# A change to a kernel

A Trainium2 kernel in raw Bass. Each change is traced through the code before it is run; then its result is given, and at the end why.

## The inputs

The reference program's inputs, by name, type and shape:

~~~text
x: float32 [16, 64, 256]
ctx_2048: float32 [16, 64, 256]
L0_ffn_Wg: float32 [8, 256]
L0_ffn_W1: float32 [8, 176, 256]
L0_ffn_W2: float32 [8, 176, 256]
L0_ffn_W3: float32 [8, 256, 176]
L1_xattn_Wq: float32 [256, 256]
L1_xattn_bq: float32 [256]
L1_xattn_Wk: float32 [256, 256]
L1_xattn_bk: float32 [256]
L1_xattn_Wv: float32 [256, 256]
L1_xattn_bv: float32 [256]
L1_xattn_Wo: float32 [256, 256]
L1_xattn_bo: float32 [256]
L1_ffn_ln_w: float32 [256]
L1_ffn_ff_ln_w: float32 [256]
L1_ffn_wq: float32 [256, 2048]
L1_ffn_wk: float32 [256, 512]
L1_ffn_wv: float32 [256, 512]
L1_ffn_wo: float32 [2048, 256]
L1_ffn_gate_w: float32 [256, 8]
L1_ffn_w1: float32 [8, 256, 896]
L1_ffn_w3: float32 [8, 256, 896]
L1_ffn_w2: float32 [8, 896, 256]
~~~

## The kernel

This version passes the check below. Parts that the changes do not touch are left out, as marked.

~~~python
import math
from contextlib import ExitStack
import numpy as np
import concourse.bass as bass
from concourse import mybir
F32 = mybir.dt.float32
F32R = mybir.dt.float32r
U32 = mybir.dt.uint32
I32 = mybir.dt.int32
ALU = mybir.AluOpType
ACT = mybir.ActivationFunctionType
AX_X = mybir.AxisListType.X
P = 128
B, S, D = 16, 64, 256
T = B * S
NT = T // P
KC = D // P
E = 8
# ... lines 19 to 21 left out
GW = 2 * H0
NG0 = HID0 // GW
NH = 16
HDC = D // NH
HD = 128
KV = 4
# ... lines 28 to 35 left out
ROW = D + 1
LN_EPS = 1e-5
# ... lines 38 to 47 left out
def after(eng, sem, count):
    if count > 0:
        eng.wait_ge(sem, count)
def build(nc, x, ctx_a, w_b, wg_b, w_c, b_c, rows_c, w_qkv, w_o, gate_d, w_f, consts, out):
# ... lines 52 to 57 left out
    with ExitStack() as stack:
        def sb(name, shape, dt=F32):
            return stack.enter_context(nc.sbuf_tensor(name, shape, dt))
        def sem(name):
            return stack.enter_context(nc.semaphore(name))
        p0 = stack.enter_context(nc.psum_tensor("p0", [P, 512], F32))
        p1 = stack.enter_context(nc.psum_tensor("p1", [P, 512], F32))
        psc = stack.enter_context(nc.psum_tensor("psc", [P, 1024], F32))
# ... lines 66 to 69 left out
        bank = [p0[:, :], p1[:, :], psc[:, 0:512], psc[:, 512:1024], p4[:, :], p5[:, :], p6[:, :], p7[:, :]]
# ... lines 71 to 79 left out
        with ExitStack() as plain:
            tensors = {n: plain.enter_context(nc.sbuf_tensor(n, s, F32)) for n, s in shapes.items()}
        halves = {n: sb(n + "_halves", s, F32R) for n, s in shapes.items()}
        WM, WQ, R1, R2, aT, xT, xTl = tensors.values()
        def half(v):
            return bass.AP(halves[v.tensor.name], v.offset, v.ap)
        def half_value(v):
            return half(v).bitcast(F32)
        cst = sb("cst", [P, NCONST])
        X = sb("X", [P, NT * D])
        XP = sb("XP", [P, NT * D])
# ... lines 91 to 94 left out
        xn = sb("xn", [P, 2, D])
        vs = sb("vs", [P, 2, KV * HD])
        e_sb = sb("e_sb", [P, NH * S])
        bd = sb("bd", [P, 2, NH * P])
# ... lines 99 to 102 left out
        ss = sb("ss", [P, 2, 1])
        ms = sb("ms", [P, 2, 1])
        rms = sb("rms", [P, 2, 1])
        mx = sb("mx", [P, NH])
# ... lines 107 to 111 left out
        dif = sb("dif", [P, 1])
        th = sb("th", [P, 1])
# ... lines 114 to 117 left out
        gtmp = sb("gtmp", [P, E])
# ... lines 119 to 130 left out
        def c(name, parts=slice(0, P)):
            a, b = CONST[name]
            return cst[parts, a:b]
        ident = c("ident")
        tile = lambda buf, t: buf[:, t * D:(t + 1) * D]
        bv_row, bo_row, lnw_row, ffw_row = (rows[:, i * D:(i + 1) * D] for i in range(4))
        wb_high, wb_low = WM[:, 0:WB], WM[:, WB:2 * WB]
        w12_b = [v[:, 0:KC * 2 * HID0].rearrange("p (k n) -> p k n", k=KC) for v in (wb_high, wb_low)]
        w3_b = [v[:, KC * 2 * HID0:].rearrange("p (c n) -> p c n", c=NC0) for v in (wb_high, wb_low)]
        wc = R1[:, 0:4 * KC * D].rearrange("p (w k n) -> p w k n", w=4, k=KC)
        n_q = KC * (NH + 2 * KV) * HD
# ... lines 142 to 147 stand in the diff
        sg = R1[:, 0:2048].rearrange("p (q b n) -> p q b n", q=2, b=2)
        xz = R1[:, 2048:3072].rearrange("p (q b n) -> p q b n", q=2, b=2)
        act_b = R1[:, 2048:4864].rearrange("p (q n) -> p q n", q=2)
        actT_b = R1[:, 4864:7680].rearrange("p (q n) -> p q n", q=2)
        actTl_b = [aT[:, 0:NC0 * P], R2[:, 0:NC0 * P]]
        silu_b = R1[:, 7680:8384].rearrange("p (q n) -> p q n", q=2)
        kbd = R2[:, 0:2048].rearrange("p (c b n) -> p c b n", c=KC, b=2)
        qkT = R2[:, 2048:3072].rearrange("p (q w n) -> p q w n", q=2, w=2)
        cx = R2[:, 3072:3328]
        cxT = R2[:, 3328:3584]
# ... lines 158 to 160 left out
        qr = R1[:, 2048:4608]
        qT = R1[:, 4608:7168]
# ... lines 163 to 169 stand in the diff
        actT_f = R1[:, 4228:4228 + 3 * FF].rearrange("p (q n) -> p q n", q=3)
        silu_f = R1[:, 6916:6916 + 2 * HF].rearrange("p (q n) -> p q n", q=2)
        ys = R1[:, 7812:7812 + 3 * D].rearrange("p (q n) -> p q n", q=3)
        yk = WQ[:, 0:NT * 2 * D].rearrange("p (t k n) -> p t k n", t=NT, k=2)
        in_cst, in_wg, in_wc, in_rows, in_wq, in_wo, in_gd, in_wf = (
            sem(n) for n in "in_cst in_wg in_wc in_rows in_wq in_wo in_gd in_wf".split())
        in_wb = [sem("in_wb0"), sem("in_wb1")]
# ... lines 177 to 183 stand in the diff
        a_sc, a_sig, a_out = (sem(n) for n in "a_sc a_sig a_out".split())
        t_x, c_x, c_xl = sem("t_x"), sem("c_x"), sem("c_xl")
        b_lg, b_log, b_th, b_gate, b_h, b_silu, b_mul, b_t, b_tA, b_tD, b_y, b_dif = (
# ... lines 187 to 194 stand in the diff
        e_ss, e_ms, e_rms, e_h2, e_h2k, e_base, e_T, e_Tc, e_lg, e_dif, e_th, e_sel, e_rank, e_pos = (
            sem(n) for n in ("e_ss e_ms e_rms e_h2 e_h2k e_base e_T e_Tc e_lg e_dif e_th e_sel "
                             "e_rank e_pos").split())
        e_sent = [sem("e_sent0"), sem("e_sent1")]
        e_tot, tables = sem("e_tot"), sem("tables")
        f_in = [sem(f"f_in{i}") for i in range(3)]
        f_w = [sem(f"f_w{i}") for i in range(3)]
        f_sent = [sem(f"f_sent{i}") for i in range(3)]
        f_t, f_tc, f_h, f_silu, f_mul, f_T, f_Tc, f_y, f_ys, f_left, f_ids = (
            sem(n) for n in "f_t f_tc f_h f_silu f_mul f_T f_Tc f_y f_ys f_left f_ids".split())
        g_in = [sem(f"g_in{t}") for t in range(NT)]
        g_sum, g_out = sem("g_sum"), sem("g_out")
# ... lines 207 to 209 left out
        def at(j, per=1, g=0):
            return per * (j + LEAD) + g + 1
        def attn_bank(m, u):
            return bank[((7, 6, 5, 6) if m < NT else (4, 5, 7, 6))[u]]
        block = stack.enter_context(nc.Block())
        @block.sync
        def _(sp):
            for t in range(NT):
                sp.dma_start(tile(X, t), x_rows[t * P:(t + 1) * P, :]).then_inc(in_x[min(t, 2)], 16)
# ... lines 219 to 273 left out
        def _(pe):
# ... lines 275 to 306 left out
            def turn_x(m, dst, guard):
                pe.wait_ge(normed, NT + m + 1)
                after(pe, *guard)
                for k in range(KC):
                    mm = pe.transpose(dst[:, k * P:(k + 1) * P], xn[:, m % 2, k * P:(k + 1) * P], ident)
                mm.then_inc(t_x, 1)
            def b_gates(t):
                pe.wait_ge(c_xl, t + 1)
                for k in range(KC):
                    for i, x_ in enumerate(x_halves(t, k)):
                        mm = pe.matmul(bank[5][:, D:D + E], half_value(x_), wg[:, k * E:(k + 1) * E],
                                       start=(k == 0 and i == 0), stop=(k == KC - 1 and i == 1))
# ... lines 319 to 324 stand in the diff
                    o = w * HID0 + g * GW
                    products(bank[2 * w + g % 2][:, 0:GW],
                             [(x_halves(t, k), [v[:, k, o:o + GW] for v in w12_b]) for k in range(KC)]).then_inc(b_h, 1)
            def b_turn(t, u):
                chunks = range(4 * u, min(4 * u + 4, NC0))
                pe.wait_ge(b_mul, NG0 * t + u + 2)
# ... lines 331 to 335 left out
            def b_down(t):
                pe.wait_ge(b_tD, 3 * t + 3)
                pe.wait_ge(wb_lo, 6)
                after(pe, res, NT + t)
                halves = (actT_b[:, t % 2, :], actTl_b[t % 2])
                products(bank[4][:, 0:D], [([v[:, ch * P:(ch + 1) * P] for v in halves], [v[:, ch, :] for v in w3_b])
# ... lines 342 to 348 stand in the diff
                main = 0 <= t1 < NT
                if main:
                    b_hidden(t1, 0)
                if t2 >= 0:
# ... lines 353 to 364 stand in the diff
                if main:
                    b_hidden(t1, 3)
                    b_turn(t1, 1)
            def turn_attn(m, u, guard):
                pe.wait_ge(s_nv, m + 1)
                pe.wait_ge(s_ng, m + 1)
# ... lines 371 to 375 left out
                mm.then_inc(s_t, 1)
            def c_project(t):
# ... lines 378 to 390 left out
                mm.then_inc(c_v, 1)
# ... lines 392 to 418 left out
            def c_outs(t):
# ... lines 420 to 423 left out
                mm.then_inc(c_wo, 1)
            pe.wait_ge(in_wc, 32)
            pe.wait_ge(res, 2 * NT)
            turn_x(NT, bank[0], (c_vc, 0))
            for s in range(NT + 3):
                t0, t1, t2, t3 = s, s - 1, s - 2, s - 3
                attn = 0 <= t2 < NT
# ... lines 431 to 443 left out
                if attn:
                    turn_attn(t2, 2, [(res, 2 * NT + t3 + 1)])
                    turn_attn(t2, 3, [(s_cD, 2 * t2 + 1)])
                    c_values(t2)
            def d_project(t, g):
                m = 2 * NT + t
# ... lines 450 to 456 stand in the diff
            def d_turn(t, g):
                pe.wait_ge(d_radd, 5 * t + g + 1)
                after(pe, *((c_xl, NT + t + 1), (e_Tc, t - 2), (d_qc, 5 * t + 1), (d_qc, 5 * t + 2),
                            (d_qc, 5 * t + 3))[g])
                if g < 2:
                    after(pe, (s_cD, s_cA)[g], 2 * (NT + t - 1))
                for i in range(4):
                    mm = pe.transpose(bank[6 + g % 2][:, i * P:(i + 1) * P],
                                      qr[:, g * 512 + i * P:g * 512 + (i + 1) * P], ident)
# ... lines 466 to 478 stand in the diff
                pe.wait_ge(d_vc, t + 1)
                for kv in range(KV):
# ... lines 481 to 495 stand in the diff
            def e_turn(t, guard):
                pe.wait_ge(e_h2, t + 1)
                after(pe, d_oD, guard)
                for k in range(KC):
                    mm = pe.transpose(bank[7][:, k * P:(k + 1) * P], h2r[:, t % 2, 0, k * P:(k + 1) * P], ident)
# ... lines 501 to 514 left out
            pe.wait_ge(res, 3 * NT)
            for s in range(NT + 4):
                t0, t1, t2, t3, t4 = s, s - 1, s - 2, s - 3, s - 4
                main, attn = 0 <= t1 < NT, 0 <= t2 < NT
                for g in range(6):
                    if main:
# ... lines 521 to 527 stand in the diff
                    turn_attn(NT + t2, 1, [(d_oD, 4 * t2), (e_pos, t2 - 1)])
                if main:
                    d_turn(t1, 4)
                if attn:
                    turn_attn(NT + t2, 2, [(d_qc, min(5 * t1 + 4, 5 * NT)), (e_Tc, t2 - 1)])
                    turn_attn(NT + t2, 3, [(d_qc, min(5 * t1 + 5, 5 * NT))])
                if main:
# ... lines 535 to 547 stand in the diff
            pe.wait_ge(d_oD, 4 * NT)
            pe.matmul(bank[4][:, 8:8 + E], c("ones"), cum[:, NT, :], start=True, stop=True).then_inc(e_tot, 1)
# ... lines 550 to 616 left out
        def _(act):
            def split_b(i):
                act.wait_ge(in_wb[i * PIECE_B // (KC * 2 * HID0)], 16)
                v = slice(i * PIECE_B, (i + 1) * PIECE_B)
                nc.scalar.copy(half(wb_high[:, v]), wb_low[:, v]).then_inc(wb_hi, 1)
            for t in range(NT):
                for b in range(2):
                    act.wait_ge(a_sc, 2 * t + b + 1)
                    after(act, a_out, 2 * (t - 2) + b + 1)
                    nc.scalar.activation(sg[:, t % 2, b, :], bank[2 * (t % 2) + b], ACT.Sigmoid,
                                         scale=1.0 / math.sqrt(S)).then_inc(a_sig, 1)
# ... lines 628 to 641 left out
            def b_copy(t, u):
# ... lines 643 to 645 left out
                nc.scalar.copy(half(actT_b[:, t % 2, 4 * u * P:4 * u * P + n]), bank[6 + u % 2][:, 0:n]).then_inc(b_tA, 1)
            for s in range(NT + 2):
# ... lines 648 to 660 left out
                if t0 < NT:
                    act.wait_ge(b_dif, t0 + 1)
                    nc.scalar.activation(th[:, :], dif[:, :], ACT.Tanh, scale=0.5).then_inc(b_th, 1)
# ... lines 664 to 666 left out
            def exps(m, scale):
                act.wait_ge(s_sub, m + 1)
                nc.scalar.activation(e_sb[:, :], e_sb[:, :], ACT.Exp, scale=scale).then_inc(s_exp, 1)
# ... lines 670 to 676 stand in the diff
                after(act, c_sc, t - 1)
                after(act, c_kbd, 4 * (t - 1))
                for w in (1, 0):
                    for n in range(KC):
# ... lines 681 to 686 stand in the diff
                attn = 0 <= t2 < NT
                if t3 >= 0:
                    act.wait_ge(c_ct, t3 + 1)
                    after(act, c_wo, t3)
                    nc.scalar.copy(cxT, bank[5][:, 0:D]).then_inc(c_ctc, 1)
# ... lines 692 to 699 left out
                if attn:
                    copy_attn(t2, 2, (c_av, t2))
# ... lines 702 to 723 stand in the diff
                if main:
                    for g in range(4):
# ... lines 726 to 742 stand in the diff
                        after(act, d_wo, t2)
                        nc.scalar.copy(half(oT[0][:, kv * 512:(kv + 1) * 512]), attn_bank(NT, kv)).then_inc(d_oA, 1)
                if 0 <= t3 < NT:
                    act.wait_ge(e_h2, t3 + 1)
                    nc.scalar.copy(h2r[:, t3 % 2, 1, 0:D], h2r[:, t3 % 2, 0, 0:D]).then_inc(e_h2k, 1)
                    act.wait_ge(e_T, t3 + 1)
                    after(act, e_lg, t3)
                    nc.scalar.copy(h2T, bank[7][:, 0:D]).then_inc(e_Tc, 1)
# ... lines 751 to 754 left out
                if attn:
                    act.wait_ge(d_xp, t2 + 1)
# ... lines 757 to 765 stand in the diff
                nc.scalar.copy(hsT[:, u, :], bank[5][:, 0:D]).then_inc(f_tc, 1)
# ... lines 767 to 770 left out
            def f_copy(j, u, n):
# ... lines 772 to 774 left out
                nc.scalar.copy(actT_f[:, u, o:o + w], bank[6 + n][:, 0:w]).then_inc(f_Tc, 1)
# ... lines 776 to 793 left out
        def _(dve):
            links = [0]
            def link(ins):
                links[0] += 1
                ins.then_inc(chain, 1)
                dve.wait_ge(chain, links[0])
            def norm_stats(n):
                t, q = n % NT, n % 2
                if n < NT:
                    dve.wait_ge(in_x[min(t, 2)], 16 if t < 2 else 16 * (NT - 2))
                else:
                    dve.wait_ge(res, n - NT + 1)
                after(dve, g_ve, n - 1)
                link(nc.vector.bn_stats(stat[:, q, :], tile(X, t)))
                nc.vector.bn_aggr(mv[:, q, :], stat[:, q, :]).then_inc(stats, 1)
            def norm_apply(n, dst, done):
                t, q = n % NT, n % 2
                dve.wait_ge(g_rstd, n + 1)
                dve.wait_ge(stats, n + 1)
                nc.vector.tensor_scalar(dst, tile(X, t), mv[:, q, 0:1], rstd[:, q, :],
                                        ALU.subtract, ALU.mult).then_inc(done, 1)
            def norm_halves(n):
# ... lines 816 to 822 left out
                ins.then_inc(normed, 1)
            def split_b(i):
                dve.wait_ge(wb_hi, i + 1)
                v = slice(i * PIECE_B, (i + 1) * PIECE_B)
                nc.vector.tensor_tensor(half(wb_low[:, v]), wb_low[:, v], half_value(wb_high[:, v]),
                                        ALU.subtract).then_inc(wb_lo, 1)
            link(nc.vector.memset(xz, 0.0))
            norm_stats(0)
            norm_halves(0)
# ... lines 832 to 838 stand in the diff
                    after(dve, a_sc, 2 * s)
                    norm_halves(s + 1)
                if s + 2 < NT:
                    norm_stats(s + 2)
                if s >= 1:
# ... lines 844 to 853 stand in the diff
                link(nc.vector.max(top[:, :], logits))
                ins = nc.vector.max_index(topi[:, :], top[:, :], logits)
                if read is not None:
# ... lines 857 to 860 left out
                nc.vector.tensor_tensor(dif[:, :], top[:, 1:2], top[:, 0:1], ALU.subtract).then_inc(dif_done, 1)
# ... lines 862 to 873 left out
            def b_muls(t, g):
                n = NG0 * t + g
                dve.wait_ge(b_silu, n + 1)
                dve.wait_ge(b_h, 2 * n + 2)
                after(dve, b_t, 3 * (t - 1))
                for i in range(2):
                    e = 2 * g + i
                    ins = nc.vector.scalar_tensor_tensor(
                        out=act_b[:, t % 2, e * H0:(e + 1) * H0], in0=silu_b[:, g % 2, i * H0:(i + 1) * H0],
                        scalar=gates[:, t % 2, e:e + 1], in1=bank[2 + g % 2][:, i * H0:(i + 1) * H0],
                        op0=ALU.mult, op1=ALU.mult)
                ins.then_inc(b_mul, 1)
            def low_x(m, src, free):
                dve.wait_ge(c_x, m + 1)
                after(dve, *free)
                nc.vector.tensor_tensor(half(xTl[:, m % 2, :]), src[:, 0:D], half_value(xT[:, m % 2, :]), ALU.subtract).then_inc(c_xl, 1)
            def b_low(t, u):
# ... lines 891 to 893 left out
                nc.vector.tensor_tensor(half(actTl_b[t % 2][:, v]), bank[6 + u % 2][:, 0:v.stop - v.start],
                                        half_value(actT_b[:, t % 2, v]), ALU.subtract).then_inc(b_tD, 1)
            for s in range(NT + 2):
                t0, t1, t2 = s, s - 1, s - 2
                main = 0 <= t1 < NT
                if t0 < NT:
# ... lines 900 to 941 stand in the diff
                after(dve, s_ng, m)
# ... lines 943 to 948 stand in the diff
                dve.wait_ge(s_t, 4 * m + u + 1)
# ... lines 950 to 955 stand in the diff
                t0, t1, t2, t3 = s, s - 1, s - 2, s - 3
                attn = 0 <= t2 < NT
                if t0 + 1 < NT:
# ... lines 959 to 969 stand in the diff
                if t0 < NT:
# ... lines 971 to 987 stand in the diff
                n = 5 * t + g
                dve.wait_ge(d_pj, 6 * t + g + 1)
                after(dve, d_radd, n - 1)
                src = heads(bank[g % 2])
                cos, sin = (c(w).rearrange("p (o n) -> p o n", o=1).to_broadcast([P, 4, HD])
                            for w in ("cos", "sin"))
                nc.vector.tensor_tensor(ra[:, g % 2, :].rearrange("p (h n) -> p h n", h=4),
                                        bank[g % 2].rearrange("p (h n) -> p h n", h=4), cos, ALU.mult)
                rbv = heads(rb[:, g % 2, :])
                for part in range(2):
                    a, b = CONST["sin"]
                    sn = cst[:, a + part * (HD // 2):a + (part + 1) * (HD // 2)].rearrange(
                        "p (o n) -> p o n", o=1).to_broadcast([P, 4, HD // 2])
                    ins = nc.vector.tensor_tensor(rbv[:, :, part, :], src[:, :, 1 - part, :], sn, ALU.mult)
                ins.then_inc(d_rope, 1)
            def route(t):
                prob = pr[:, 2 * t:2 * t + 2]
                top_two(bank[5][:, 0:E], e_lg, None, e_dif, gtmp[:, 0:1], e_th, t, prob)
                link(nc.vector.tensor_scalar(hot[:, t, 0, :], c("iota_e"), topf[:, 0:1], None, ALU.is_equal))
                link(nc.vector.tensor_scalar(hot[:, t, 1, :], c("iota_e"), topf[:, 1:2], None, ALU.is_equal))
                link(nc.vector.tensor_tensor(msel[:, t, :], hot[:, t, 0, :], hot[:, t, 1, :], ALU.add))
                nc.vector.tensor_tensor(cum[:, t + 1, :], cum[:, t, :], msel[:, t, :], ALU.add).then_inc(e_sel, 1)
# ... lines 1010 to 1018 left out
            def low_x2(t):
                dve.wait_ge(c_x, 2 * NT + t + 1)
                after(dve, d_pj, 6 * (t - 1))
                nc.vector.tensor_tensor(half(xTl[:, t % 2, :]), bank[6][:, 0:D], half_value(xT[:, t % 2, :]),
                                        ALU.subtract).then_inc(c_xl, 1)
            def slot_rows_of(t):
                dve.wait_ge(d_xp, t + 1)
                dve.wait_ge(e_rms, t + 1)
                after(dve, e_sent[t % 2], 32 * (t // 2))
# ... lines 1028 to 1030 left out
                nc.vector.scalar_tensor_tensor(out=h2r[:, t % 2, 0, 0:D], in0=tile(XP, t),
                                               scalar=th[:, :], in1=ffw_row, op0=ALU.mult, op1=ALU.mult).then_inc(e_h2, 1)
# ... lines 1033 to 1046 stand in the diff
                    for g in range(2, 4):
                        rope(t1, g)
# ... lines 1049 to 1069 stand in the diff
                        after(dve, d_wo, t2)
# ... lines 1071 to 1086 stand in the diff
            link(nc.vector.tensor_copy(tl[:, :], tot_i[:, :]))
            link(nc.vector.tensor_scalar(tl[:, :], tl[:, :], 1.0, None, ALU.max))
            link(nc.vector.tensor_tensor_scan(cinc[:, :], c("ones")[:, 0:E], tl[:, :], 0.0, ALU.mult, ALU.add))
            b24 = lambda v: v.rearrange("p (n o) -> p n o", o=1).to_broadcast([P, 24, E])
            b8 = lambda v: v.rearrange("p (o n) -> p o n", o=1).to_broadcast([P, 24, E])
# ... lines 1092 to 1137 left out
            dve.wait_ge(e_base, NT)
            for t in range(NT):
# ... lines 1140 to 1142 left out
                nc.vector.scalar_tensor_tensor(out=tile(X, t), in0=yk[:, t, 1, :], scalar=pr[:, 2 * t + 1:2 * t + 2],
                                               in1=tile(X, t), op0=ALU.mult, op1=ALU.add).then_inc(g_sum, 1)
        @block.gpsimd
        def _(pool):
            for s_, per in F_PER:
                pool.sem_inc(s_, per * LEAD)
            exponent = minus_half[:, :]
            nc.gpsimd.memset(exponent, -0.5).then_inc(halved, 1)
            pool.wait_ge(halved, 1)
            def inv_sqrt(src, scale, tmp, tmp_done, count, dst, done):
                nc.gpsimd.tensor_scalar(tmp, src, scale, LN_EPS, ALU.mult, ALU.add).then_inc(tmp_done, 1)
                pool.wait_ge(tmp_done, count)
                nc.gpsimd.tensor_tensor(dst, tmp, exponent, ALU.pow).then_inc(done, 1)
            def norm(n, last):
                q = n % 2
                pool.wait_ge(stats, n + 1)
                after(pool, *last)
# ... lines 1160 to 1165 stand in the diff
                pool.wait_ge(s_rs, m + 1)
                after(pool, s_t, 4 * (m - 1))
                v = bd[S:P, m % 2, :].rearrange("p (h k) -> p h k", h=NH)[:, :, S:P]
                e_v = e_sb[S:P, :].rearrange("p (h k) -> p h k", h=NH)
                r = rsum[S:P, :].rearrange("p (h o) -> p h o", o=1).to_broadcast([S, NH, S])
                nc.gpsimd.tensor_tensor(v, e_v, r, ALU.mult).then_inc(s_ng, 1)
                pool.wait_ge(s_ng, m + 1)
# ... lines 1173 to 1175 left out
            for s in range(NT + 1):
# ... lines 1177 to 1179 left out
                if t0 < NT:
                    after(pool, c_sc, t0)
                    for k in range(KC):
                        pool.wait_ge(c_qkc, 4 * t0 + 1 + k)
                        for b in range(2):
                            kT = qkT[:, t0 % 2, 1, k * P + S * b:k * P + S * b + S]
                            nc.gpsimd.tensor_tensor(
                                kbd[:, k, b, :].rearrange("p (h n) -> p h n", h=8),
                                kT.rearrange("p (o n) -> p o n", o=1).to_broadcast([P, 8, S]), hm,
# ... lines 1189 to 1198 stand in the diff
                        pool.wait_ge(d_rope, 5 * t1 + g + 1)
                        after(pool, d_T, 5 * (t1 - 1) + g + 1)
                        nc.gpsimd.tensor_tensor(qr[:, g * 512:(g + 1) * 512], ra[:, g % 2, :], rb[:, g % 2, :],
                                                ALU.add).then_inc(d_radd, 1)
                        if g == 1 and t0 < NT:
# ... lines 1204 to 1222 stand in the diff
                    pool.wait_ge(filled, 16 * E * (T // P))
                    for k in range(2):
# ... lines 1225 to 1230 stand in the diff
                pool.wait_ge(f_ids, at(j))
            def send(j, u):
# ... lines 1233 to 1312 left out
~~~

## The check

Each version is built for the chip and then run in the instruction-level simulator with its race detector on. The run must end, and the outputs must be finite and agree with the reference within bounds. A version can fail by a data race, a semaphore race, a deadlock, NaN or inf, wrong values, a read of memory that it has not written, or a refusal by the build. The simulator fills memory that was never written with NaN and refuses most reads of bytes that still belong to an earlier tile.

## Change 1, to the kernel above

~~~diff
--- before.py
+++ after.py
@@ -142,6 +142,9 @@
         n_o = NH * D
         wq_high, wq_low = WQ[:, :], WM[:, 0:n_q]
         wo_low, wo_high = WM[:, n_q:n_q + n_o], WM[:, n_q + n_o:n_q + 2 * n_o]
+        sq_junk = WM[:, n_q + 2 * n_o:n_q + 2 * n_o + D]
+        n_m = n_q + 2 * n_o + D
+        ident_h, causal_h = WM[:, n_m:n_m + P], WM[:, n_m + P:n_m + P + S]
         wqkv = [v.rearrange("p (k n) -> p k n", k=KC) for v in (wq_high, wq_low)]
         wo_d = [v.rearrange("p (h n) -> p h n", h=NH) for v in (wo_high, wo_low)]
         ctxb = WQ[:, 0:NT * 2 * D].rearrange("p (t n) -> p t n", t=NT)
@@ -163,7 +166,6 @@
         oT = [R1[:, 7168:9216], R2[:, 1536:3584]]
         h2T = R1[:, 9216:9472]
         h2r = R2[:, 0:4 * ROW].rearrange("p (q k n) -> p q k n", q=2, k=2)
-        sq_junk = R2[:, 4 * ROW:4 * ROW + D]
         hs = R1[:, 0:3 * ROW].rearrange("p (q n) -> p q n", q=3)
         hsT = R1[:, 772:772 + 3 * D].rearrange("p (q n) -> p q n", q=3)
         act_f = R1[:, 1540:1540 + 3 * FF].rearrange("p (q n) -> p q n", q=3)
@@ -177,7 +179,7 @@
         wb_hi, wb_lo, wq_hi, wq_lo, wo_hi, wo_lo = (sem(n) for n in "wb_hi wb_lo wq_hi wq_lo wo_hi wo_lo".split())
         in_x = [sem("in_x0"), sem("in_x1"), sem("in_x_rest")]
         in_ctx = [sem(f"in_ctx{t}") for t in range(NT)]
-        filled, halved = sem("filled"), sem("halved")
+        filled, halved, zeroed, masked = sem("filled"), sem("halved"), sem("zeroed"), sem("masked")
         chain = sem("v_chain")
         stats, g_ve, g_rstd, normed = (sem(n) for n in "stats g_ve g_rstd normed".split())
         res = sem("res")
@@ -187,8 +189,8 @@
             sem(n) for n in "b_lg b_log b_th b_gate b_h b_silu b_mul b_t b_tA b_tD b_y b_dif".split())
         c_qk, c_qkc, c_v, c_vc, c_kbd, c_sc, c_av, c_cx, c_ct, c_ctc, c_wo = (
             sem(n) for n in "c_qk c_qkc c_v c_vc c_kbd c_sc c_av c_cx c_ct c_ctc c_wo".split())
-        s_free, s_sub, s_exp, s_rs, s_nv, s_ng, s_t, s_cA, s_cD = (
-            sem(n) for n in "s_free s_sub s_exp s_rs s_nv s_ng s_t s_cA s_cD".split())
+        s_sub, s_exp, s_rs, s_nv, s_ng, s_t, s_cA, s_cD = (
+            sem(n) for n in "s_sub s_exp s_rs s_nv s_ng s_t s_cA s_cD".split())
         d_z, d_ss, d_ms, d_rms, d_pj, d_rope, d_radd, d_vc, d_T, d_qc, d_sc, d_av, d_oA, d_oD, d_wo, d_xp = (
             sem(n) for n in ("d_z d_ss d_ms d_rms d_pj d_rope d_radd d_vc d_T d_qc d_sc d_av d_oA "
                              "d_oD d_wo d_xp").split())
@@ -319,6 +321,7 @@
                 mm.then_inc(b_lg, 1)
             def b_hidden(t, g):
                 pe.wait_ge(c_xl, t + 1)
+                pe.wait_ge(wb_lo, 4)
                 n = NG0 * t + g
                 for w, free in ((0, b_silu), (1, b_mul)):
                     after(pe, free, n - 1)
@@ -342,7 +345,6 @@
                                            for ch in range(NC0)]).then_inc(b_y, 1)
             pe.wait_ge(in_cst, 16)
             pe.wait_ge(in_wg, 16)
-            pe.wait_ge(wb_lo, 4)
             pe.wait_ge(res, NT)
             for s in range(NT + 2):
                 t0, t1, t2 = s, s - 1, s - 2
@@ -353,12 +355,13 @@
                     b_turn(t2, 2)
                 if main:
                     b_hidden(t1, 1)
+                if t0 < NT:
+                    turn_x(t0, bank[5], (b_log, t0))
+                if main:
+                    b_hidden(t1, 2)
                 if t2 >= 0:
                     b_down(t2)
-                if t0 < NT:
-                    turn_x(t0, bank[5], (b_log, t0))
-                if main:
-                    b_hidden(t1, 2)
+                if main:
                     b_turn(t1, 0)
                 if t0 < NT:
                     b_gates(t0)
@@ -450,7 +453,7 @@
                 if g == 0:
                     pe.wait_ge(c_xl, NT + t + 1)
                     pe.wait_ge(wq_lo, 12)
-                after(pe, *((d_xp, t - 1), (d_vc, t), (d_rope, 5 * t + 1), (d_rope, 5 * t + 2),
+                after(pe, *((d_rope, 5 * t), (d_xp, t - 1), (d_rope, 5 * t + 1), (d_rope, 5 * t + 2),
                             (d_rope, 5 * t + 3), (d_rope, 5 * t + 4))[g])
                 products(bank[g % 2], [(x_halves(m, k), [v[:, k, g * 512:(g + 1) * 512] for v in wqkv])
                                        for k in range(KC)]).then_inc(d_pj, 1)
@@ -466,13 +469,19 @@
                 mm.then_inc(d_T, 1)
             def d_scores(t):
                 pe.wait_ge(d_qc, 5 * t + 5)
-                after(pe, *((s_free, t) if t else (s_sub, NT)))
+                pe.wait_ge(s_sub, NT + t)
+                pe.wait_ge(masked, 2)
+                causal = half(causal_h).rearrange("p (o k) -> p o k", o=1).to_broadcast([P, NH // 2, S])
+                for i in range(2):
+                    pe.matmul(psc[:, i * 512:(i + 1) * 512].rearrange("p (h k) -> p h k", h=NH // 2),
+                              half(ident_h), causal, start=True, stop=False)
                 for h in range(NH):
                     kv = NH + h // (NH // KV)
                     for b in range(2):
                         mm = pe.matmul(psc[S * b:S * b + S, h * S:(h + 1) * S],
                                        qT[:, h * P + S * b:h * P + S * b + S],
-                                       qT[:, kv * P + S * b:kv * P + S * b + S], start=True, stop=True)
+                                       qT[:, kv * P + S * b:kv * P + S * b + S],
+                                       start=False, stop=(h % 8 == 7))
                 mm.then_inc(d_sc, 1)
             def d_values(t):
                 m = NT + t
@@ -481,15 +490,15 @@
                     after(pe, (s_cA, s_cD)[kv % 2], 2 * m + kv // 2 + 1)
                     pe.matmul(attn_bank(m, kv), vs[:, m % 2, kv * HD:(kv + 1) * HD],
                               aT[:, kv * 512:(kv + 1) * 512], start=True, stop=True).then_inc(d_av, 1)
-            def d_outs(t, last_rope, heads):
+            def d_outs(t, last_values, heads):
                 if heads.start == 0:
                     pe.wait_ge(wo_lo, 2)
-                    after(pe, d_rope, last_rope)
+                    after(pe, d_vc, last_values)
                 for h in heads:
                     if h % 4 == 0:
                         pe.wait_ge(d_oD, 4 * t + h // 4 + 1)
                     for i, j in ((0, 0), (0, 1), (1, 0)):
-                        mm = pe.matmul(bank[0][:, 0:D], half(oT[i][:, h * P:(h + 1) * P]), half(wo_d[j][:, h, :]),
+                        mm = pe.matmul(bank[1][:, 0:D], half(oT[i][:, h * P:(h + 1) * P]), half(wo_d[j][:, h, :]),
                                        start=(h == 0 and i == j), stop=(h == NH - 1 and i == 1))
                 if heads.stop == NH:
                     mm.then_inc(d_wo, 1)
@@ -521,7 +530,7 @@
                         d_project(t1, g)
                         if g >= 2:
                             d_turn(t1, g - 2)
-                    if g == 3 and t4 >= 0:
+                    if g == 4 and t4 >= 0:
                         e_ranks(t4)
                 if attn:
                     turn_attn(NT + t2, 0, [(d_oD, 4 * t2)])
@@ -535,13 +544,13 @@
                     d_scores(t1)
                 if attn:
                     d_values(t2)
-                    d_outs(t2, min(5 * t1 + 5, 5 * NT), range(0, NH // 2))
+                    d_outs(t2, min(t1 + 1, NT), range(0, NH // 2))
                 if 0 <= t3 < NT:
                     e_turn(t3, 4 * min(t2 + 1, NT))
                 if t0 < NT:
                     turn_x(2 * NT + t0, bank[6], (d_oD, 4 * t2 + 4 if attn else 0))
                 if attn:
-                    d_outs(t2, min(5 * t1 + 5, 5 * NT), range(NH // 2, NH))
+                    d_outs(t2, min(t1 + 1, NT), range(NH // 2, NH))
                 if 0 <= t3 < NT:
                     e_logits(t3)
             pe.wait_ge(e_pos, NT)
@@ -670,7 +679,7 @@
             def copy_attn(m, u, free):
                 act.wait_ge(s_t, 4 * m + u + 1)
                 after(act, *free)
-                nc.scalar.copy(aT[:, u * 512:(u + 1) * 512], attn_bank(m, u)).then_inc(s_cA, 1)
+                nc.scalar.copy(aT[:, u * 512:(u + 1) * 512], attn_bank(m, u)).then_inc((s_cA, s_cD)[u % 2], 1)
             act.wait_ge(in_wc, 32)
             def copy_qk(t):
                 act.wait_ge(c_qk, 2 * t + 2)
@@ -681,6 +690,16 @@
                         nc.scalar.activation(qkT[:, t % 2, w, n * P:(n + 1) * P],
                                              bank[1][:, (2 * w + n) * P:(2 * w + n + 1) * P], ACT.Identity,
                                              bias=bqk[:, 2 * w + n:2 * w + n + 1]).then_inc(c_qkc, 1)
+            def split(high, low, i, n, ready, done):
+                act.wait_ge(ready, 16)
+                v = slice(i * n, (i + 1) * n)
+                nc.scalar.copy(half(high[:, v]), low[:, v]).then_inc(done, 1)
+            def squares(t):
+                act.wait_ge(d_z, t + 1)
+                after(act, d_ms, t - 1)
+                after(act, d_ss, t)
+                after(act, e_ss, min(t - 3, NT))
+                nc.scalar.activation(sq_junk, tile(XP, t), ACT.Square, accum_out=ss[:, t % 2, :]).then_inc(d_ss, 1)
             copy_x(NT, bank[0], (c_x, NT))
             for s in range(NT + 3):
                 t0, t1, t2, t3 = s, s - 1, s - 2, s - 3
@@ -702,22 +721,24 @@
                     act.wait_ge(c_av, t2 + 1)
                     after(act, c_ct, t2)
                     nc.scalar.copy(cx, bank[4][:, 0:D]).then_inc(c_cx, 1)
-            def split(high, low, i, n, ready, done):
-                act.wait_ge(ready, 16)
-                v = slice(i * n, (i + 1) * n)
-                nc.scalar.copy(half(high[:, v]), low[:, v]).then_inc(done, 1)
-            act.wait_ge(c_v, NT)
-            for i in range(12):
-                split(wq_high, wq_low, i, 512, in_wq, wq_hi)
+                if s >= NT:
+                    act.wait_ge(c_v, NT)
+                    for i in range(4):
+                        split(wq_high, wq_low, 4 * (s - NT) + i, 512, in_wq, wq_hi)
+                if s == NT + 1:
+                    squares(0)
+                    nc.scalar.copy(half(ident_h), ident).then_inc(masked, 1)
+                    nc.scalar.copy(half(causal_h), c("causal")).then_inc(masked, 1)
+            def gate(t):
+                act.wait_ge(e_dif, t + 1)
+                nc.scalar.activation(gtmp[:, 0:1], dif[:, :], ACT.Tanh, scale=0.5).then_inc(e_th, 1)
             for s in range(NT + 4):
-                t0, t1, t2, t3 = s, s - 1, s - 2, s - 3
+                t0, t1, t2, t3, t4 = s, s - 1, s - 2, s - 3, s - 4
                 main, attn = 0 <= t1 < NT, 0 <= t2 < NT
-                if t0 < NT:
-                    act.wait_ge(d_z, t0 + 1)
-                    after(act, d_ms, t0 - 1)
-                    after(act, d_ss, t0)
-                    after(act, e_ss, min(t3, NT))
-                    nc.scalar.activation(sq_junk, tile(XP, t0), ACT.Square, accum_out=ss[:, t0 % 2, :]).then_inc(d_ss, 1)
+                if 0 < t0 < NT:
+                    squares(t0)
+                if t4 >= 0 and not main:
+                    gate(t4)
                 if s == 1:
                     for i in range(2):
                         split(wo_high, wo_low, i, 2048, in_wo, wo_hi)
@@ -726,17 +747,21 @@
                         act.wait_ge(d_T, 5 * t1 + g + 1)
                         after(act, d_sc, t1)
                         nc.scalar.copy(qT[:, g * 512:(g + 1) * 512], bank[6 + g % 2]).then_inc(d_qc, 1)
+                        if g == 0 and t4 >= 0:
+                            gate(t4)
                         if g == 3:
                             act.wait_ge(d_pj, 6 * t1 + 6)
                             after(act, d_av, 4 * (t1 - 1))
                             nc.scalar.copy(vs[:, t1 % 2, :], bank[1]).then_inc(d_vc, 1)
                 if attn:
                     copy_attn(NT + t2, 0, (d_av, 4 * t2))
+                    copy_attn(NT + t2, 1, (d_av, 4 * t2))
                 if main:
                     act.wait_ge(d_T, 5 * t1 + 5)
                     nc.scalar.copy(qT[:, 4 * 512:5 * 512], bank[6]).then_inc(d_qc, 1)
                 if attn:
                     copy_attn(NT + t2, 2, (d_av, 4 * t2))
+                    copy_attn(NT + t2, 3, (d_av, 4 * t2))
                 if attn:
                     for kv in range(KV):
                         act.wait_ge(d_av, 4 * t2 + kv + 1)
@@ -757,9 +782,6 @@
                     after(act, e_ms, t2)
                     act.wait_ge(d_ss, min(t0 + 1, NT))
                     nc.scalar.activation(sq_junk, tile(XP, t2), ACT.Square, accum_out=th[:, :]).then_inc(e_ss, 1)
-                if 0 <= t3 < NT:
-                    act.wait_ge(e_dif, t3 + 1)
-                    nc.scalar.activation(gtmp[:, 0:1], dif[:, :], ACT.Tanh, scale=0.5).then_inc(e_th, 1)
             def f_copy_x(j, u):
                 act.wait_ge(f_t, at(j))
                 act.wait_ge(f_h, at(j - 3, 4, 3))
@@ -832,7 +854,6 @@
             norm_stats(1)
             norm_halves(1)
             norm_stats(2)
-            link(nc.vector.memset(bd[:, :, :], 0.0))
             link(nc.vector.memset(cum[:, 0, :], 0.0))
             for s in range(1, NT + 1):
                 if s + 1 < NT:
@@ -844,10 +865,8 @@
                     t = s - 1
                     dve.wait_ge(a_out, 2 * t + 2)
                     nc.vector.tensor_tensor(tile(X, t), tile(X, t), bank[4 + t % 2][:, 0:D], ALU.add).then_inc(res, 1)
-                if s >= 5:
+                if 5 <= s < NT:
                     split_b(s - 5)
-            split_b(4)
-            split_b(5)
             dve.wait_ge(in_cst, 16)
             def top_two(logits, ready, read, dif_done, th_src, th_done, t, prob):
                 dve.wait_ge(ready, t + 1)
@@ -900,42 +919,40 @@
                     norm_stats(NT + t0)
                     after(dve, t_x, t0 - 1)
                     norm_apply(NT + t0, xn[:, t0 % 2, :], normed)
+                if s == 0:
+                    split_b(3)
                 if main:
                     b_muls(t1, 0)
                 if t2 >= 0:
                     b_low(t2, 2)
                 if main:
                     b_muls(t1, 1)
+                if t0 < NT:
+                    low_x(t0, bank[5], (b_h, 2 * NG0 * (t0 - 1)))
+                if main:
+                    b_muls(t1, 2)
                 if t2 >= 0:
                     dve.wait_ge(b_y, t2 + 1)
                     nc.vector.tensor_tensor(tile(X, t2), tile(X, t2), bank[4][:, 0:D], ALU.add).then_inc(res, 1)
-                if t0 < NT:
-                    low_x(t0, bank[5], (b_h, 2 * NG0 * (t0 - 1)))
-                if main:
-                    b_muls(t1, 2)
+                if main:
                     b_low(t1, 0)
                 if t0 < NT:
                     b_gating(t0)
                 if main:
                     b_muls(t1, 3)
                     b_low(t1, 1)
+                if s == 1:
+                    split_b(4)
+                    split_b(5)
             sc_v = psc[:, :].rearrange("p (h k) -> p h k", h=NH)
             e_v = e_sb[:, :].rearrange("p (h k) -> p h k", h=NH)
             def over_keys(v, parts=slice(0, P)):
                 return v[parts, :].rearrange("p (h o) -> p h o", o=1).to_broadcast([v[parts, :].shape[0], NH, S])
-            def softmax_mask(m, ready, count):
-                dve.wait_ge(ready, count)
+            def softmax_shift(m):
+                link(nc.vector.tensor_reduce(mx[:, :], sc_v, AX_X, ALU.max))
                 after(dve, s_nv, m)
                 after(dve, s_ng, m)
-                mask = c("causal").rearrange("p (o k) -> p o k", o=1).to_broadcast([P, NH, S])
-                nc.vector.tensor_tensor(e_v, sc_v, mask, ALU.add).then_inc(s_free, 1)
-            def softmax_shift(m, src):
-                if src is e_v:
-                    dve.wait_ge(s_free, m - NT + 1)
-                link(nc.vector.tensor_reduce(mx[:, :], src, AX_X, ALU.max))
-                after(dve, s_nv, m)
-                after(dve, s_ng, m)
-                nc.vector.tensor_tensor(e_v, src, over_keys(mx), ALU.subtract).then_inc(s_sub, 1)
+                nc.vector.tensor_tensor(e_v, sc_v, over_keys(mx), ALU.subtract).then_inc(s_sub, 1)
             def softmax_weights(m):
                 dve.wait_ge(s_exp, m + 1)
                 link(nc.vector.tensor_reduce(sums[:, :], e_v, AX_X, ALU.add))
@@ -943,6 +960,8 @@
                 nc.vector.reciprocal(rsum[:, :], sums[:, :]).then_inc(s_rs, 1)
                 dve.wait_ge(s_rs, m + 1)
                 after(dve, s_t, 4 * (m - 1))
+                if m == 0:
+                    dve.wait_ge(zeroed, NT)
                 v = bd[0:S, m % 2, :].rearrange("p (h k) -> p h k", h=NH)[:, :, 0:S]
                 nc.vector.tensor_tensor(v, e_v[0:S], over_keys(rsum, slice(0, S)), ALU.mult).then_inc(s_nv, 1)
             def copy_attn(m, u, free):
@@ -950,6 +969,15 @@
                 after(dve, *free)
                 nc.vector.tensor_copy(aT[:, u * 512:(u + 1) * 512], attn_bank(m, u)).then_inc(s_cD, 1)
             dve.wait_ge(in_rows, 16)
+            def split(high, low, i, n, ready, done):
+                dve.wait_ge(ready, i + 1)
+                v = slice(i * n, (i + 1) * n)
+                nc.vector.tensor_tensor(half(low[:, v]), low[:, v], half_value(high[:, v]), ALU.subtract).then_inc(done, 1)
+            def rms_apply(t):
+                dve.wait_ge(d_rms, t + 1)
+                after(dve, t_x, 2 * NT + t - 1)
+                nc.vector.scalar_tensor_tensor(out=xn[:, t % 2, :], in0=tile(XP, t), scalar=rms[:, t % 2, :],
+                                               in1=lnw_row, op0=ALU.mult, op1=ALU.mult).then_inc(normed, 1)
             norm_stats(2 * NT)
             norm_apply(2 * NT, xn[:, 0, :], normed)
             for s in range(NT + 3):
@@ -959,11 +987,7 @@
                     norm_stats(2 * NT + t0 + 1)
                 if 0 <= t1 < NT:
                     dve.wait_ge(c_sc, t1 + 1)
-                    softmax_shift(t1, sc_v)
-                if t3 >= 0:
-                    dve.wait_ge(c_wo, t3 + 1)
-                    link(nc.vector.tensor_tensor(tile(X, t3), tile(X, t3), bank[5][:, D:2 * D], ALU.add))
-                    nc.vector.tensor_tensor(tile(X, t3), tile(X, t3), bo_row, ALU.add).then_inc(res, 1)
+                    softmax_shift(t1)
                 if t0 + 1 < NT:
                     after(dve, t_x, NT + t0)
                     norm_apply(2 * NT + t0 + 1, xn[:, (t0 + 1) % 2, :], normed)
@@ -971,17 +995,23 @@
                     dve.wait_ge(c_v, t0 + 1)
                     after(dve, c_av, t0 - 3)
                     nc.vector.tensor_tensor(vs_c[:, t0 % 4, :], bank[0][:, D:2 * D], bv_row, ALU.add).then_inc(c_vc, 1)
+                if t3 >= 0:
+                    dve.wait_ge(c_wo, t3 + 1)
+                    link(nc.vector.tensor_tensor(tile(X, t3), tile(X, t3), bank[5][:, D:2 * D], ALU.add))
+                    nc.vector.tensor_tensor(tile(X, t3), tile(X, t3), bo_row, ALU.add).then_inc(res, 1)
                 if attn:
                     copy_attn(t2, 1, (c_av, t2))
                     copy_attn(t2, 3, (c_av, t2))
                 if 0 <= t1 < NT:
                     softmax_weights(t1)
-            def split(high, low, i, n, ready, done):
-                dve.wait_ge(ready, i + 1)
-                v = slice(i * n, (i + 1) * n)
-                nc.vector.tensor_tensor(half(low[:, v]), low[:, v], half_value(high[:, v]), ALU.subtract).then_inc(done, 1)
-            for i in range(12):
-                split(wq_high, wq_low, i, 512, wq_hi, wq_lo)
+                if s >= NT:
+                    for i in range(4):
+                        split(wq_high, wq_low, 4 * (s - NT) + i, 512, wq_hi, wq_lo)
+                if s == NT:
+                    norm_stats(3 * NT)
+                    norm_apply(3 * NT, tile(XP, 0), d_z)
+                if s == NT + 1:
+                    rms_apply(0)
             def heads(v):
                 return v.rearrange("p (h x n) -> p h x n", h=4, x=2)
             def rope(t, g):
@@ -1033,14 +1063,16 @@
             for s in range(NT + 4):
                 t0, t1, t2, t3, t4 = s, s - 1, s - 2, s - 3, s - 4
                 main, attn = 0 <= t1 < NT, 0 <= t2 < NT
-                if t0 < NT:
+                if 0 < t0 < NT:
                     norm_stats(3 * NT + t0)
                 if main:
                     rope(t1, 0)
-                if t0 < NT:
+                if 0 < t0 < NT:
                     norm_apply(3 * NT + t0, tile(XP, t0), d_z)
                 if main:
                     rope(t1, 1)
+                if t4 >= 0:
+                    route(t4)
                 if 0 <= t3 < NT:
                     slot_rows_of(t3)
                 if main:
@@ -1049,21 +1081,12 @@
                 if s == 1:
                     for i in range(2):
                         split(wo_high, wo_low, i, 2048, wo_hi, wo_lo)
+                if main:
+                    rope(t1, 4)
                 if t4 >= 0:
                     places(t4)
-                if main:
-                    rope(t1, 4)
-                if t0 < NT:
-                    dve.wait_ge(d_rms, t0 + 1)
-                    after(dve, t_x, 2 * NT + t0 - 1)
-                    nc.vector.scalar_tensor_tensor(out=xn[:, t0 % 2, :], in0=tile(XP, t0), scalar=rms[:, t0 % 2, :],
-                                                   in1=lnw_row, op0=ALU.mult, op1=ALU.mult).then_inc(normed, 1)
-                if attn:
-                    copy_attn(NT + t2, 1, (d_av, 4 * t2))
-                if attn:
-                    copy_attn(NT + t2, 3, (d_av, 4 * t2))
-                if main:
-                    softmax_mask(NT + t1, d_sc, t1 + 1)
+                if 0 < t0 < NT:
+                    rms_apply(t0)
                 if attn:
                     for kv in range(KV):
                         dve.wait_ge(d_oA, 4 * t2 + kv + 1)
@@ -1071,16 +1094,16 @@
                         v = slice(kv * 512, (kv + 1) * 512)
                         nc.vector.tensor_tensor(half(oT[1][:, v]), attn_bank(NT, kv), half_value(oT[0][:, v]),
                                                 ALU.subtract).then_inc(d_oD, 1)
+                if main:
+                    dve.wait_ge(d_sc, t1 + 1)
+                    softmax_shift(NT + t1)
                 if t0 < NT:
                     low_x2(t0)
                 if main:
-                    softmax_shift(NT + t1, e_v)
                     softmax_weights(NT + t1)
                 if attn:
                     dve.wait_ge(d_wo, t2 + 1)
-                    nc.vector.tensor_tensor(tile(XP, t2), tile(XP, t2), bank[0][:, 0:D], ALU.add).then_inc(d_xp, 1)
-                if 0 <= t3 < NT:
-                    route(t3)
+                    nc.vector.tensor_tensor(tile(XP, t2), tile(XP, t2), bank[1][:, 0:D], ALU.add).then_inc(d_xp, 1)
             dve.wait_ge(e_tot, 1)
             link(nc.vector.tensor_scalar(tot_i[:, :], bank[4][:, 8:8 + E], float(P - 1), None, ALU.add))
             link(nc.vector.tensor_scalar(tot_i[:, :], tot_i[:, :], 7, None, ALU.logical_shift_right))
@@ -1160,6 +1183,10 @@
                 inv_sqrt(mv[:, q, 1:2], 1.0, ve[:, q, :], g_ve, n + 1, rstd[:, q, :], g_rstd)
             for n in range(2 * NT):
                 norm(n, (normed, n - 1))
+                if n >= NT:
+                    i = n - NT
+                    nc.gpsimd.memset(bd[:, i // 4, i % 4 * 512:(i % 4 + 1) * 512], 0.0).then_inc(zeroed, 1)
+            pool.wait_ge(zeroed, NT)
             def weights(m, own, count):
                 after(pool, own, count)
                 pool.wait_ge(s_exp, m + 1)
@@ -1189,10 +1216,13 @@
                                 ALU.mult).then_inc(c_kbd, 1)
                 if t1 >= 0:
                     weights(t1, c_kbd, 4 * min(t0 + 1, NT))
+            norm(3 * NT, (normed, 3 * NT - 1))
+            pool.wait_ge(d_ss, 1)
+            inv_sqrt(ss[:, 0, :], 1.0 / D, ms[:, 0, :], d_ms, 1, rms[:, 0, :], d_rms)
             for s in range(NT + 4):
                 t0, t1, t2, t3, t4 = s, s - 1, s - 2, s - 3, s - 4
                 main, attn = 0 <= t1 < NT, 0 <= t2 < NT
-                if t0 < NT:
+                if 0 < t0 < NT:
                     norm(3 * NT + t0, (d_z, t0 - 1))
                 if main:
                     for g in range(5):
@@ -1204,19 +1234,6 @@
                             pool.wait_ge(d_ss, t0 + 1)
                             after(pool, normed, 3 * NT + t0 - 1)
                             inv_sqrt(ss[:, t0 % 2, :], 1.0 / D, ms[:, t0 % 2, :], d_ms, t0 + 1, rms[:, t0 % 2, :], d_rms)
-                elif t0 < NT:
-                    pool.wait_ge(d_ss, t0 + 1)
-                    inv_sqrt(ss[:, t0 % 2, :], 1.0 / D, ms[:, t0 % 2, :], d_ms, t0 + 1, rms[:, t0 % 2, :], d_rms)
-                if main:
-                    if t4 >= 1:
-                        pool.wait_ge(e_sent[(t4 - 1) % 2], 32 * ((t4 - 1) // 2 + 1))
-                    weights(NT + t1, d_radd, 5 * t1 + 5)
-                if attn:
-                    pool.wait_ge(e_ss, t2 + 1)
-                    nc.gpsimd.tensor_scalar(gtmp[:, 4:5], th[:, :], 1.0 / D, LN_EPS, ALU.mult, ALU.add).then_inc(e_ms, 1)
-                    pool.wait_ge(e_ms, t2 + 1)
-                    nc.gpsimd.tensor_tensor(th[:, :], gtmp[:, 4:5], exponent, ALU.pow).then_inc(e_rms, 1)
-                    nc.gpsimd.tensor_tensor(tile(X, t2), tile(X, t2), tile(XP, t2), ALU.add).then_inc(e_base, 1)
                 if t4 >= 0:
                     pool.wait_ge(e_pos, t4 + 1)
                     pool.wait_ge(e_h2k, t4 + 1)
@@ -1225,6 +1242,18 @@
                         nc.gpsimd.indirect_dma_start(
                             slot_rows, bass.IndirectOffsetOnAxis(ap=pos[:, t4, k:k + 1], axis=0),
                             h2r[:, t4 % 2, k, :], None).then_inc(e_sent[t4 % 2], 16)
+                if 0 <= t3 < NT:
+                    nc.gpsimd.tensor_tensor(tile(X, t3), tile(X, t3), tile(XP, t3), ALU.add).then_inc(e_base, 1)
+                if main:
+                    if t4 >= 0:
+                        pool.wait_ge(e_sent[t4 % 2], 32 * (t4 // 2 + 1))
+                    after(pool, e_base, t3 + 1)
+                    weights(NT + t1, d_radd, 5 * t1 + 5)
+                if attn:
+                    pool.wait_ge(e_ss, t2 + 1)
+                    nc.gpsimd.tensor_scalar(gtmp[:, 4:5], th[:, :], 1.0 / D, LN_EPS, ALU.mult, ALU.add).then_inc(e_ms, 1)
+                    pool.wait_ge(e_ms, t2 + 1)
+                    nc.gpsimd.tensor_tensor(th[:, :], gtmp[:, 4:5], exponent, ALU.pow).then_inc(e_rms, 1)
             def destinations(j, u):
                 pool.wait_ge(f_in[u], 16 * (j // 3 + 1))
                 nc.gpsimd.tensor_copy(ids[:, u:u + 1], hs[:, u, D:D + 1].bitcast(U32)).then_inc(f_ids, 1)
~~~

### Trace

1. Hunks in order.
 - Views: `sq_junk` moves from R2 to WM, and `ident_h`, `causal_h` are new in WM.
 - Semaphores: `zeroed`, `masked` come, `s_free` goes.
 - PE phase B: `wb_lo` 4 moves into `b_hidden`, and `b_down` moves after `b_hidden(t1, 2)`.
 - PE phase D: `d_project` guards, mask matmuls in `d_scores`, `d_outs` in bank 1, `e_ranks` at g == 4.
 - ACT: D copies u = 1, 3 (`s_cD`), wq splits and `squares(0)` in the tail of C, `gate`.
 - DVE: `bd` memset removed, `split_b` spread out, `softmax_mask` removed, `rms_apply(0)` early, `route` one trip later.
 - Pool: memsets of `bd`, early norm of 3*NT, sends before `weights`, `e_base` one trip later.

2. WM space. n_q = 2*24*128 = 6144 and n_o = 4096, so `sq_junk` is 14336:14592, `ident_h` 14592:14720, `causal_h` 14720:14784. `silu_b` gives GW = 352 and HID0 = 1408, so WB = 5632 + 2816 = 8448 and the `wb_low` view ends at 16896. The views fit and miss `wo_high` (10240:14336).

3. Do they overwrite live `w3_b` low columns (14080:16896)? The last reader is `b_down(7)`. `squares(0)` waits `d_z` 1, which follows `norm_stats(3 * NT)` with its wait on `res` 2*NT+1, after every phase B `res`. The two copies follow on ACT. The DMA lines that fill WM are left out; a load over these columns cannot be judged.

4. Split in B. NT = 8. DVE runs `split_b` 0, 1, 2 at s = 5, 6, 7, then 3 at B trip 0, then 4 and 5 at the end of trip 1. `b_hidden(0,0)` runs at trip 1 after `wb_lo` 4; `b_down(0)` at trip 2 waits 6. DVE reaches 4 and 5 after `b_low(0,1)`, which needs nothing from `b_down`. No cycle.

5. B order. PE runs hidden 1, `turn_x`, hidden 2, `b_down(t2)`, `b_turn(t1,0)`; DVE runs muls 1, `low_x`, muls 2, the residual add, `b_low(t1,0)`. They match. `low_x(t0)` waits `b_h` 8*(t0-1), covering the readers of tile t0-2.

6. `bd`. Pool writes eight pieces (i//4 = 0, 1; four of 512) for n = 8..15 and waits `zeroed` 8 itself; DVE waits it at m == 0 before its first write. PE reads only after `s_nv` and `s_ng`. Closed.

7. Tail of C. At s = 8 DVE finishes `softmax_weights(7)`, splits 0..3, then `norm_stats(24)` and `norm_apply(24)`. Pool has finished `weights(7)` and runs `norm(3 * NT, ...)`, whose `stats` 25 comes from that DVE code. At s = 9 ACT splits 4..7 and squares; pool needs `d_ss` 1, DVE needs `d_rms` 1. A line, not a ring. `rms_apply(0)` waits `t_x` 15, so xn[0]'s last C reader (m = 14) is done.
 Could ACT writing WQ at s = 8 hit a C operand? `act.wait_ge(c_v, NT)` still stands before it. The view of `vs_c` is left out, so its buffer is not known.

8. Moved residual add in C. DVE now waits `c_v` t0+1 before `c_wo` t3+1. The PE wait needing that add, `(res, 2 * NT + t3 + 1)`, is in `turn_attn(t2, 2)`, after the left-out part that must hold the projection. Nothing printed makes a cycle.

9. Bank 1 in D. Does `d_project(t, 1)` overwrite projection 5 of tile t-1 before ACT reads it? At t = 1 `(d_xp, 0)` waits for nothing and no `d_outs` ran in the trip before. But `d_scores(0)` waited `d_qc` 5, and ACT issues the `vs` copy before the copy that makes `d_qc` 5. The Trainium skill's PSUM page calls the ScalarE queue strict FIFO, so that read is over. Later, `d_outs` waits `d_vc` t1+1, and the next project waits `d_xp` t-1, exactly the last add. Bank 0 has `(d_rope, 5 * t)`.

10. Mask matmuls. Both operands are F32R, and each output is 8*64 = 512 fp32 in one bank. Per the skill's PSUM page `first_mm` clears a bank over the quadrants written; here the start matmul covers all 128 partitions and sets all columns, so the head matmuls with `start=False` add. One start per bank, no second clear. The sum is the score plus the mask row, the add that DVE did before. `masked` 2 covers both operands. The mask's value is not printed; a finite one is assumed, as an infinite one times zero would give NaN.

11. psc and `e_sb`. `pe.wait_ge(s_sub, NT + t)` means shift NT+t-1 has read both banks. `softmax_shift` waits `s_nv` m and `s_ng` m before writing `e_sb`. In trip s PE's scores need only the previous trip's shift; DVE's new wait for `d_sc` stands after the `d_oD` work, whose `d_values` follow the scores. No ring.

12. `s_cD` now has two producers. The first ACT increment follows `s_t` 4*NT+2, from PE work after `c_values(7)`, which needed all 16 DVE increments. Ordered, and D counts stay two per tile. Bank 6 (u = 3) is still covered by `s_cD`, bank 7 by `s_cA`. ACT's order 0, 1, qT 4, 2, 3 matches PE's turns.

13. `route(t4)`. With main, ACT copies g = 0 and enters `gate`, needing `e_dif` after `rope(t1,1)`. Projections 0, 1, 2 and turn 0 need at most rope 0, so both sides arrive. Projection 4 needs rope 2, after route; `e_ranks` comes after it. The tail calls `gate` first. Bank 5's next overwriter, turn 1, waits `e_pos` t2-1 = t4+1, which implies route and places are done. The ranks' bank is left out.

14. Sends. `slot_rows_of(7)` needs `e_sent[1]` 96 from tiles 1, 3, 5; tile 5 is sent at s = 9, the reader at s = 10, and tile 7's send needs `e_h2k` 8 afterwards. Tile 6 needs tile 4, sent at s = 8. Each wait has one possible set of increments.

15. `e_base` for t3 runs after last trip's pool wait on `e_ss` t3+1, which followed `d_xp`. DVE's last wait for NT is met at s = 10. `th` is rewritten by ACT after its wait on `e_h2` t3+1.

16. Forecast: no fault found in printed lines. The riskiest access is bank 1 at t = 1, closed by `d_scores` waiting `d_qc` 5 behind the `vs` copy; the remaining doubt is left-out DMA targets in WM.

Verdict before the run: it passes the check (chance of passing: 77 in 100).

### Result

The version passed the check.

## Why change 1 passed

A near version failed with a data race:

~~~text
RaceCondition: Serialization hazard (Pool instruction with Q7 core 4 reading SBUF partitions 64-79 then Pool instruction with Q7 core 0 reading SBUF partitions 64-79): the earlier instruction is Pool instruction #138 and engine Pool is only synchronized with Pool instructions through #137 when the current instruction issues; two Q7 cores both reading, or both writing, the same 16 SBUF partitions at the same time can corrupt data and hang the Pool engine (seen on trn2 hardware). Make the Pool engine wait for the earlier instruction's completion before it issues the current one.
Earlier instruction:
[cut]
~~~

From that version to this one:

~~~diff
--- before.py
+++ after.py
@@ -1248,5 +1248,5 @@
                     if t4 >= 0:
                         pool.wait_ge(e_sent[t4 % 2], 32 * (t4 // 2 + 1))
-                        pool.wait_ge(e_base, t3 + 1)
+                    after(pool, e_base, t3 + 1)
                     weights(NT + t1, d_radd, 5 * t1 + 5)
                 if attn:
~~~

The easiest place to break is the Pool trip s = 3. There t3 = 0 and t4 = -1, so the moved add `nc.gpsimd.tensor_tensor(tile(X, t3), ...)` runs for the first time, directly before `weights(NT + 2, d_radd, 15)`.

The add covers all 128 partitions, so Q7 core 4 reads partitions 64-79. `weights` reads `e_sb[S:P, :]`, which starts at partition 64, so core 0 reads the same partitions. Its `d_radd` wait covers Pool's work only up to the last rotary add, which stands before this add, and `s_exp` and `s_rs` come from other engines. Only `after(pool, e_base, t3 + 1)` orders the pair, with count 1 here.

The near version placed that wait under `if t4 >= 0`, so it was missing at s = 3. Its message names core 4, then core 0, on partitions 64-79, with Pool synchronized only through #137. #138 is likely the tile 0 add, since the message does not print the instruction.

At s = 1 and s = 2 the count is -1 and 0 and no such add has run. From s = 4 both forms wait.

The deciding rule comes from the message: two cores must not read the same 16 partitions at once without a completion wait between the instructions. The Trainium skill's GPSIMD page adds that consecutive Pool instructions are no barrier between cores.

The trace in hindsight. The forecast was right, but no step reached the deciding place. Step 15 handled the moved `e_base` add, checking its inputs and DVE's last wait, and never compared its Q7 cores with those of the following `weights`. Step 16 named bank 1 as the riskiest access instead. 

Step 12's claim that `c_values(7)` "needed all 16 DVE increments" rests on left-out lines; the printed wait in `turn_attn(7, 3)` shows only 15. Steps 3, 7, 8, 10 and 13 also leave something to unprinted lines or values: WM loads, the buffer of `vs_c`, the projection, the mask value and the ranks' bank. The pass settles these doubts for the simulator; a chip run is not run.

To carry over. When a Pool compute instruction is moved next to one whose operands start at another partition, map the cores of both from their start partitions, and check on each early trip, where guards such as `t4 >= 0` are false, that Pool waits for the first one's completion.
